# A change to a kernel

A Trainium2 kernel in Tile for eight cores. Each change is traced through the code before it is run; then its result is given, and at the end why.

## The inputs

From the reference program:

~~~python
kernel_name = 'mk_xattn_seq_d1_seqx_r8_9db978'
~~~

The reference program's inputs, by name, type and shape, before any split over the cores:

~~~text
x: bfloat16 [8, 56, 256]
ctx_2048: bfloat16 [8, 1500, 256]
L0_xattn_ln1_scale: bfloat16 [256]
L0_xattn_ln1_offset: bfloat16 [256]
L0_xattn_wq1: bfloat16 [256, 2048]
L0_xattn_bq1: bfloat16 [2048]
L0_xattn_wk1: bfloat16 [256, 2048]
L0_xattn_bk1: bfloat16 [2048]
L0_xattn_wv1: bfloat16 [256, 2048]
L0_xattn_bv1: bfloat16 [2048]
L0_xattn_wo1: bfloat16 [2048, 256]
L0_xattn_bo1: bfloat16 [256]
L0_xattn_bias_k1: bfloat16 [1, 1, 16, 128]
L0_xattn_bias_v1: bfloat16 [1, 1, 16, 128]
L0_xattn_ln2_scale: bfloat16 [256]
L0_xattn_ln2_offset: bfloat16 [256]
L0_xattn_wq2: bfloat16 [256, 2048]
L0_xattn_bq2: bfloat16 [2048]
L0_xattn_wk2: bfloat16 [256, 2048]
L0_xattn_bk2: bfloat16 [2048]
L0_xattn_wv2: bfloat16 [256, 2048]
L0_xattn_bv2: bfloat16 [2048]
L0_xattn_wo2: bfloat16 [2048, 256]
L0_xattn_bo2: bfloat16 [256]
L0_xattn_bias_k2: bfloat16 [1, 1, 16, 128]
L0_xattn_bias_v2: bfloat16 [1, 1, 16, 128]
L0_xattn_ln_mlp_scale: bfloat16 [256]
L0_xattn_ln_mlp_offset: bfloat16 [256]
L0_xattn_w_fc1: bfloat16 [256, 1024]
L0_xattn_b_fc1: bfloat16 [1024]
L0_xattn_w_fc2: bfloat16 [1024, 256]
L0_xattn_b_fc2: bfloat16 [256]
~~~

## The kernel

This version passes the check below.

~~~python
from concourse import mybir
from concourse.masks import make_identity
FP = mybir.dt.float32
BF = mybir.dt.bfloat16
ACTF = mybir.ActivationFunctionType
ALU = mybir.AluOpType
AX = mybir.AxisListType
H = 16
NQ = 28
W = H * NQ
NT = 12
TL = 93
SHIFT = 40.0
SCALE = 128.0 ** -0.5
EPS = 1e-5
def input_shard_spec():
    c = ("core_a", "core_b", "hbm")
    return {"x": (c, None, None), "ctx_2048": (c, None, None)}
class K:
    def __init__(self, tc, ins, outs):
        self.tc, self.nc, self.ins, self.out = tc, tc.nc, ins, outs[0]
    def w(self, name):
        return self.ins["L0_xattn_" + name]
    def load(self):
        nc, cp, ins = self.nc, self.const, self.ins
        self.x_in = cp.tile([56, 256], BF, name="x_in")
        nc.sync.dma_start(out=self.x_in[:], in_=ins["x"][0])
        ctx = ins["ctx_2048"][0]
        self.ctx = cp.tile([128, NT, 256], BF, name="ctx")
        nc.vector.memset(self.ctx[0:1, NT - 1, :], 0.0)
        nc.scalar.dma_start(out=self.ctx[:, 0:11, :], in_=ctx[0:1408, :].rearrange("(p i) d -> p i d", i=11))
        nc.scalar.dma_start(out=self.ctx[1:81, 11, :], in_=ctx[1408:1488, :])
        nc.scalar.dma_start(out=self.ctx[81:93, 11, :], in_=ctx[1488:1500, :])
        self.vec = {}
        rows = {
            "a": [("ln1_scale", 2), ("ln1_offset", 2), ("bq1", 16)],
            "b": [("bk1", 16), ("bias_k1", 16), ("bv1", 16), ("bo1", 2)],
            "c": [("ln2_scale", 2), ("ln2_offset", 2), ("bq2", 16), ("bk2", 16), ("bias_k2", 16), ("bv2", 16), ("bo2", 2)],
            "d": [("ln_mlp_scale", 2), ("ln_mlp_offset", 2), ("b_fc1", 8), ("b_fc2", 2)],
        }
        self.rowt = {}
        def vecs(grp):
            n = sum(r for _, r in rows[grp])
            t = cp.tile([n, 128], BF, name="vr_" + grp)
            o = 0
            for nm, r in rows[grp]:
                src = self.w(nm)
                if nm.startswith("bias"):
                    s = src[0, 0]
                else:
                    s = src.rearrange("(r p) -> r p", p=128)
                nc.gpsimd.dma_start(out=t[o:o + r, :], in_=s)
                o += r
            self.rowt[grp] = (t, n)
        def brow(L):
            bv = cp.tile([1, 2048], BF, name=f"bvr{L}")
            bb = cp.tile([1, 2048], BF, name=f"bbr{L}")
            nc.gpsimd.dma_start(out=bv[:], in_=self.w(f"bv{L}")[None, :])
            nc.gpsimd.dma_start(out=bb[:], in_=self.w(f"bias_v{L}")[0].rearrange("a h k -> a (h k)"))
            return bv, bb
        self.rows = rows
        vecs("a")
        vecs("b")
        self.br = {1: brow(1)}
        self.wt = {}
        def wqk(nm, half):
            t = cp.tile([128, 2, 1024], BF, name=f"{nm}_{half}")
            nc.sync.dma_start(out=t[:], in_=self.w(nm).rearrange("(a p) n -> p a n", p=128)[:, :, half * 1024:(half + 1) * 1024])
            self.wt[nm, half] = t
        def wo(nm):
            t = cp.tile([128, H, 256], BF, name=nm)
            nc.sync.dma_start(out=t[:], in_=self.w(nm).rearrange("(h p) n -> p h n", p=128))
            self.wt[nm] = t
        wqk("wk1", 0)
        wqk("wq1", 0)
        wqk("wk1", 1)
        wqk("wq1", 1)
        for half in range(2):
            wqk("wk2", half)
        for half in range(2):
            wqk("wv1", half)
        wo("wo1")
        for half in range(2):
            wqk("wq2", half)
        for half in range(2):
            wqk("wv2", half)
        wo("wo2")
        vecs("c")
        self.br[2] = brow(2)
        vecs("d")
        t = cp.tile([128, 2, 1024], BF, name="w_fc1")
        nc.sync.dma_start(out=t[:], in_=self.w("w_fc1").rearrange("(a p) n -> p a n", p=128))
        self.wt["w_fc1"] = t
        t = cp.tile([128, 8, 256], BF, name="w_fc2")
        nc.sync.dma_start(out=t[:], in_=self.w("w_fc2").rearrange("(h p) n -> p h n", p=128))
        self.wt["w_fc2"] = t
    def consts(self):
        nc, cp = self.nc, self.const
        self.idb = cp.tile([128, 128], BF, name="idb")
        make_identity(nc, self.idb[:])
        self.idf = cp.tile([128, 128], FP, name="idf")
        nc.vector.tensor_copy(self.idf[:], self.idb[:])
        self.ones = cp.tile([128, 128], BF, name="ones")
        nc.vector.memset(self.ones[:], 1.0)
        self.avg = cp.tile([128, 128], FP, name="avg")
        nc.vector.memset(self.avg[:], 1.0 / 256.0)
        self.e0 = cp.tile([128, TL], BF, name="e0")
        nc.vector.memset(self.e0[:], 0.0)
        nc.vector.memset(self.e0[:, 0:1], 1.0)
        self.shift = cp.tile([128, 1], FP, name="shift")
        nc.vector.memset(self.shift[:], -SHIFT)
        self.eps = cp.tile([128, 1], FP, name="eps")
        nc.vector.memset(self.eps[:], EPS)
        self.bvd = {}
        for L in (1, 2):
            t = cp.tile([TL, 2048], BF, name=f"bvd{L}")
            nc.gpsimd.memset(t[:], 0.0)
            self.bvd[L] = t
    def vec_cols(self, grp):
        nc = self.nc
        t, n = self.rowt[grp]
        ps = self.pp.tile([128, 128], BF, name="pj", tag="pj")
        nc.tensor.transpose(ps[:, 0:n], t[:], self.idb[0:n, 0:n])
        c = self.const.tile([128, n], FP, name="vc_" + grp)
        nc.vector.tensor_copy(c[:], ps[:, 0:n])
        o = 0
        for nm, r in self.rows[grp]:
            self.vec[nm] = c[:, o:o + r]
            o += r
    def kb(self, L):
        nc = self.nc
        t = self.const.tile([128, H], FP, name=f"kb{L}")
        nc.vector.tensor_sub(t[:], self.vec[f"bias_k{L}"], self.vec[f"bk{L}"])
        self.vec[f"kb{L}"] = t
        t = self.const.tile([128, H], BF, name=f"bvb{L}")
        nc.vector.tensor_copy(t[:], self.vec[f"bv{L}"])
        self.vec[f"bvb{L}"] = t
        bv, bb = self.br[L]
        nc.gpsimd.tensor_sub(self.bvd[L][0:1, :], bb[:], bv[:])
    def copy(self, eng, o, i):
        if eng == "a":
            self.nc.scalar.copy(o, i)
        else:
            self.nc.vector.tensor_copy(o, i)
    def ctx_transposes(self):
        nc = self.nc
        self.ctxT = [self.const.tile([128, NT, 128], BF, name=f"ctxT{d}") for d in range(2)]
        k = 0
        for i0 in range(0, NT, 4):
            for d in range(2):
                ps = self.pp.tile([128, 4, 128], BF, name="pj", tag="pj")
                for j in range(4):
                    i = i0 + j
                    n = TL if i == NT - 1 else 128
                    nc.tensor.transpose(ps[:, j, 0:n], self.ctx[0:n, i, d * 128:(d + 1) * 128], self.idb[0:n, 0:n])
                e = "av"[k % 2]
                k += 1
                if i0 == 8:
                    self.copy(e, self.ctxT[d][:, 8:11, :], ps[:, 0:3, :])
                    self.copy(e, self.ctxT[d][:, 11, 0:TL], ps[:, 3, 0:TL])
                else:
                    self.copy(e, self.ctxT[d][:, i0:i0 + 4, :], ps[:])
    def wk_alloc(self, L):
        self.wkT = getattr(self, "wkT", {})
        for half in range(2):
            self.wkT[L, half] = self.const.tile([128, 8, 256], BF, name=f"wkT{L}_{half}")
    def wk_group(self, L, hp, eng):
        nc = self.nc
        half, h0 = hp // 4, (hp % 4) * 2
        wk = self.wt[f"wk{L}", half]
        ps = self.pp.tile([128, 2, 2, 128], BF, name="pj", tag="pj")
        for j in range(2):
            for d in range(2):
                nc.tensor.transpose(ps[:, j, d, :], wk[:, d, (h0 + j) * 128:(h0 + j + 1) * 128], self.idb[:])
        self.copy(eng, self.wkT[L, half][:, h0:h0 + 2, :], ps[:].rearrange("p a b c -> p a (b c)"))
    def wout(self, nm, h):
        return self.wt[nm][:, h, :]
    def wcol(self, nm, d, h):
        return self.wt[nm, h // 8][:, d, (h % 8) * 128:(h % 8 + 1) * 128]
    def bo_eff(self, L):
        nc = self.nc
        ps = self.pp.tile([128, 2], FP, name="pj", tag="pj")
        for h in range(H):
            for d in range(2):
                nc.tensor.matmul(ps[:, d:d + 1], lhsT=self.wt[f"wo{L}"][:, h, d * 128:(d + 1) * 128],
                                 rhs=self.vec[f"bvb{L}"][:, h:h + 1], start=(h == 0 and d == 0), stop=(h == H - 1),
                                 skip_group_check=True)
        t = self.const.tile([128, 2], FP, name=f"boe{L}")
        nc.vector.tensor_add(t[:], ps[:], self.vec[f"bo{L}"])
        self.vec[f"boe{L}"] = t
    def new_x(self, g):
        return self.wk.tile([128, 2, 2, NQ], FP, name=f"xs{g}", tag=f"xs{g}", bufs=2)
    def ln(self, g, xs, sc, of, hT):
        nc, wk = self.nc, self.wk
        nc.vector.tensor_mul(xs[:, :, 1, :], xs[:, :, 0, :], xs[:, :, 0, :])
        ps = self.pp.tile([128, 2, NQ], FP, name="pj", tag="pj")
        for d in range(2):
            nc.tensor.matmul(ps[:], lhsT=self.avg[:], rhs=xs[:, d, :, :], start=(d == 0), stop=(d == 1))
        st = wk.tile([128, 2, NQ], FP, name=f"st{g}", tag=f"st{g}")
        nc.vector.tensor_copy(st[:], ps[:])
        m2 = wk.tile([128, NQ], FP, name=f"m2{g}", tag=f"m2{g}")
        nc.vector.tensor_mul(m2[:], st[:, 0, :], st[:, 0, :])
        nc.vector.tensor_sub(m2[:], st[:, 1, :], m2[:])
        rs = wk.tile([128, NQ], FP, name=f"rs{g}", tag=f"rs{g}")
        nc.scalar.activation(rs[:], m2[:], ACTF.Ln, bias=self.eps[:], scale=1.0)
        nc.scalar.activation(rs[:], rs[:], ACTF.Exp, scale=-0.5)
        xc = wk.tile([128, 2, NQ], FP, name=f"xc{g}", tag=f"xc{g}")
        nc.vector.tensor_sub(xc[:], xs[:, :, 0, :], st[:, 0:1, :].to_broadcast([128, 2, NQ]))
        nc.vector.tensor_mul(xc[:], xc[:], rs[:].unsqueeze(1).to_broadcast([128, 2, NQ]))
        for d in range(2):
            nc.vector.tensor_scalar(hT[:, d, :], xc[:, d, :], self.vec[sc][:, d:d + 1], self.vec[of][:, d:d + 1],
                                    op0=ALU.mult, op1=ALU.add)
    def proj_q(self, g, L, hT, qh, qt, hp0, hp1):
        nc = self.nc
        n = hp1 - hp0
        ps = self.pp.tile([128, n, NQ], FP, name="pj", tag="pj")
        for h in range(hp0, hp1):
            for d in range(2):
                nc.tensor.matmul(ps[:, h - hp0, :], lhsT=self.wcol(f"wq{L}", d, h), rhs=hT[:, d, :],
                                 start=(d == 0), stop=(d == 1))
        nc.vector.tensor_tensor(qh[:, hp0:hp1, :], ps[:], self.vec[f"bq{L}"][:, hp0:hp1].unsqueeze(2).to_broadcast([128, n, NQ]), op=ALU.add)
        pts = [self.pp.tile([128, n, NQ], FP, name="pj", tag="pj") for _ in range(2)]
        for d in range(2):
            for h in range(hp0, hp1):
                nc.tensor.matmul(pts[d][:, h - hp0, :], lhsT=self.wkT[L, h // 8][:, h % 8, d * 128:(d + 1) * 128],
                                 rhs=qh[:, h, :], start=True, stop=True)
        self.copy("a", qt[0][:, hp0:hp1, :], pts[0][:])
        self.copy("v", qt[1][:, hp0:hp1, :], pts[1][:])
    def bias_prod(self, g, L, qh):
        t = self.wk.tile([128, H, NQ], BF, name=f"bp{g}", tag=f"bp{g}")
        self.nc.gpsimd.tensor_mul(t[:], qh[:], self.vec[f"kb{L}"][:].unsqueeze(2).to_broadcast([128, H, NQ]))
        return t
    def attend(self, g, L, qt, bp, u, hooks=None):
        nc, wk = self.nc, self.wk
        qf = [q[:].rearrange("p h q -> p (h q)") for q in qt]
        acc = None
        prev = None
        for i in range(NT):
            n = TL if i == NT - 1 else 128
            s = self.ps.tile([128, W], FP, name="s", tag="s")
            nc.tensor.matmul(s[0:n, :], lhsT=self.ctxT[0][:, i, 0:n], rhs=qf[0], start=True, stop=False)
            nc.tensor.matmul(s[0:n, :], lhsT=self.ctxT[1][:, i, 0:n], rhs=qf[1], start=False, stop=(i < NT - 1))
            if i == NT - 1:
                nc.tensor.matmul(s[0:n, :], lhsT=self.e0[:], rhs=bp[:].rearrange("p h q -> p (h q)"), start=False, stop=True)
            p = wk.tile([128, W], BF, name="p", tag="p", bufs=5) if i < NT - 1 else wk.tile([128, W], BF, name="plast", tag=f"pl{g}")
            nc.scalar.activation(p[0:n, :], s[0:n, :], ACTF.Exp, bias=self.shift[0:n, :], scale=SCALE)
            for d in range(2):
                nc.tensor.matmul(u[:, d, 0:W], lhsT=self.ctx[0:n, i, d * 128:(d + 1) * 128], rhs=p[0:n, :],
                                 start=(i == 0), stop=(i == NT - 1))
            if i == 1:
                acc = wk.tile([128, W], FP, name=f"acc{g}", tag=f"acc{g}")
                nc.vector.tensor_add(acc[:], prev[:], p[:])
            elif 1 < i < NT - 2:
                nc.vector.tensor_add(acc[:], acc[:], p[:])
            elif i == NT - 2:
                accb = wk.tile([128, W], BF, name=f"accb{g}", tag=f"accb{g}")
                nc.vector.tensor_add(accb[:], acc[:], p[:])
            prev = p
            if hooks and i in hooks:
                hooks[i]()
        return accb, prev
    def finish(self, g, L, accb, pl, u, xs):
        nc, wk = self.nc, self.wk
        us = [wk.tile([128, H, NQ], BF, name=f"us{d}", tag=f"us{d}{g}") for d in range(2)]
        self.copy("a", us[0][:].rearrange("p h q -> p (h q)"), u[:, 0, 0:W])
        self.copy("v", us[1][:].rearrange("p h q -> p (h q)"), u[:, 1, 0:W])
        lp = self.pp.tile([112, 4], FP, name="pj", tag="pj")
        for j in range(4):
            nc.tensor.matmul(lp[:, j:j + 1], lhsT=accb[:, j * 112:(j + 1) * 112], rhs=self.ones[:, 0:1], start=True, stop=False)
            nc.tensor.matmul(lp[:, j:j + 1], lhsT=pl[0:TL, j * 112:(j + 1) * 112], rhs=self.ones[0:TL, 0:1], start=False, stop=True)
        rl = wk.tile([112, 4], FP, name=f"rl{g}", tag=f"rl{g}")
        nc.vector.reciprocal(rl[:], lp[:])
        dg = wk.tile([112, 4, 112], BF, name=f"dg{g}", tag=f"dg{g}")
        nc.vector.tensor_mul(dg[:], self.idb[0:112, 0:112].unsqueeze(1).to_broadcast([112, 4, 112]),
                             rl[:].unsqueeze(2).to_broadcast([112, 4, 112]))
        rb = self.pp.tile([128, W], FP, name="pj", tag="pj")
        nc.tensor.matmul(rb[:], lhsT=self.ones[0:112, :], rhs=dg[:].rearrange("p a b -> p (a b)"), start=True, stop=True)
        rbs = wk.tile([128, H, NQ], FP, name=f"rbs{g}", tag=f"rbs{g}")
        nc.scalar.copy(rbs[:].rearrange("p h q -> p (h q)"), rb[:])
        cs = wk.tile([128, H, NQ], BF, name=f"cs{g}", tag=f"cs{g}")
        xo = self.pp.tile([128, 2, NQ], FP, name="pj", tag="pj")
        for half in range(2):
            cp = self.pp.tile([128, 8, NQ], FP, name="pj", tag="pj")
            for h in range(half * 8, half * 8 + 8):
                nc.tensor.matmul(cp[:, h % 8, :], lhsT=self.bvd[L][:, h * 128:(h + 1) * 128], rhs=pl[0:TL, h * NQ:(h + 1) * NQ], start=True, stop=False)
                for d in range(2):
                    nc.tensor.matmul(cp[:, h % 8, :], lhsT=self.wcol(f"wv{L}", d, h), rhs=us[d][:, h, :], start=False, stop=(d == 1))
            sl = slice(half * 8, half * 8 + 8)
            nc.vector.tensor_mul(cs[:, sl, :], cp[:], rbs[:, sl, :])
        for h in range(H):
            for d in range(2):
                nc.tensor.matmul(xo[:, d, :], lhsT=self.wt[f"wo{L}"][:, h, d * 128:(d + 1) * 128], rhs=cs[:, h, :],
                                 start=(h == 0 and d == 0), stop=(h == H - 1), skip_group_check=True)
        xn = self.new_x(g)
        xb = wk.tile([128, 2, NQ], FP, name=f"xb{g}", tag=f"xb{g}")
        nc.vector.tensor_add(xb[:], xs[:, :, 0, :], self.vec[f"boe{L}"][:].unsqueeze(2).to_broadcast([128, 2, NQ]))
        nc.vector.tensor_add(xn[:, :, 0, :], xo[:], xb[:])
        return xn
    def body(self):
        tc, nc = self.tc, self.nc
        nc.scalar.preload_act_table_set("natural_log_exp_and_others")
        self.load()
        self.consts()
        xps = self.pp.tile([128, 2, 56], BF, name="pj", tag="pj")
        for d in range(2):
            nc.tensor.transpose(xps[:, d, :], self.x_in[:, d * 128:(d + 1) * 128], self.idb[0:56, 0:56])
        xs = []
        for g in range(2):
            t = self.new_x(g)
            nc.vector.tensor_copy(t[:, :, 0, :], xps[:, :, g * NQ:(g + 1) * NQ])
            xs.append(t)
        self.vec_cols("a")
        hT = [[self.wk.tile([128, 2, NQ], BF, name=f"hT{g}", tag=f"hT{g}") for g in range(2)]]
        for g in range(2):
            self.ln(g, xs[g], "ln1_scale", "ln1_offset", hT[0][g])
        self.wk_alloc(1)
        self.wk_alloc(2)
        def new_q(g):
            qh = self.wk.tile([128, H, NQ], BF, name=f"qh{g}", tag=f"qh{g}")
            qt = [self.wk.tile([128, H, NQ], BF, name=f"qt{g}{d}", tag=f"qt{g}{d}", bufs=2) for d in range(2)]
            return qh, qt
        q = {}
        for g in range(2):
            q[1, g] = new_q(g)
        for hp in range(4):
            self.wk_group(1, hp, "av"[hp % 2])
        for g in range(2):
            self.proj_q(g, 1, hT[0][g], *q[1, g], 0, 8)
        self.ctx_transposes()
        for hp in range(4, 8):
            self.wk_group(1, hp, "av"[hp % 2])
        for g in range(2):
            self.proj_q(g, 1, hT[0][g], *q[1, g], 8, 16)
        self.vec_cols("b")
        self.kb(1)
        bp = {}
        for g in range(2):
            bp[g] = self.bias_prod(g, 1, q[1, g][0])
        def u_tile():
            return self.pu.tile([128, 2, 512], FP, name="u", tag="u")
        def wk2(hp):
            return lambda: self.wk_group(2, hp, "a")
        hooks = {i: wk2(i - 2) for i in range(2, 10)}
        u = u_tile()
        acc, pl = self.attend(0, 1, q[1, 0][1], bp[0], u, hooks)
        self.bo_eff(1)
        self.vec_cols("c")
        self.kb(2)
        def post1(g, acc, pl, u):
            xs[g] = self.finish(g, 1, acc, pl, u, xs[g])
            hT2 = self.wk.tile([128, 2, NQ], BF, name=f"hT{g}", tag=f"hT{g}")
            self.ln(g, xs[g], "ln2_scale", "ln2_offset", hT2)
            q[2, g] = new_q(g)
            self.proj_q(g, 2, hT2, *q[2, g], 0, 8)
            self.proj_q(g, 2, hT2, *q[2, g], 8, 16)
            bp[g] = self.bias_prod(g, 2, q[2, g][0])
        post1(0, acc, pl, u)
        u = u_tile()
        acc, pl = self.attend(1, 1, q[1, 1][1], bp[1], u)
        post1(1, acc, pl, u)
        self.bo_eff(2)
        self.vec_cols("d")
        u = u_tile()
        acc, pl = self.attend(0, 2, q[2, 0][1], bp[0], u)
        h3 = self.wk.tile([128, 2, 56], BF, name="h3")
        xs[0] = self.finish(0, 2, acc, pl, u, xs[0])
        self.ln(0, xs[0], "ln_mlp_scale", "ln_mlp_offset", h3[:, :, 0:NQ])
        u = u_tile()
        acc, pl = self.attend(1, 2, q[2, 1][1], bp[1], u)
        xs[1] = self.finish(1, 2, acc, pl, u, xs[1])
        x3 = self.wk.tile([128, 2, 56], FP, name="x3")
        self.ln(1, xs[1], "ln_mlp_scale", "ln_mlp_offset", h3[:, :, NQ:56])
        for g in range(2):
            nc.gpsimd.tensor_add(x3[:, :, g * NQ:(g + 1) * NQ], xs[g][:, :, 0, :],
                                 self.vec["b_fc2"].unsqueeze(2).to_broadcast([128, 2, NQ]))
        gs = self.wk.tile([128, 8, 56], BF, name="gs")
        gb = self.wk.tile([128, 8, 56], FP, name="gb")
        for half in range(2):
            fp = self.pp.tile([128, 4, 56], FP, name="pj", tag="pj")
            for f in range(half * 4, half * 4 + 4):
                for d in range(2):
                    nc.tensor.matmul(fp[:, f % 4, :], lhsT=self.wt["w_fc1"][:, d, f * 128:(f + 1) * 128], rhs=h3[:, d, :],
                                     start=(d == 0), stop=(d == 1))
            sl = slice(half * 4, half * 4 + 4)
            nc.vector.tensor_tensor(gb[:, sl, :], fp[:], self.vec["b_fc1"][:, sl].unsqueeze(2).to_broadcast([128, 4, 56]), op=ALU.add)
            nc.scalar.activation(gs[:, sl, :], gb[:, sl, :], ACTF.Gelu)
        y = self.pp.tile([56, 256], FP, name="pj", tag="pj")
        for d in range(2):
            nc.tensor.matmul(y[:, d * 128:(d + 1) * 128], lhsT=x3[:, d, :], rhs=self.idf[:], start=(d == 0), stop=False, skip_group_check=True)
        for f in range(8):
            nc.tensor.matmul(y[:], lhsT=gs[:, f, :], rhs=self.wt["w_fc2"][:, f, :], start=False, stop=(f == 7), skip_group_check=True)
        ys = self.wk.tile([56, 256], BF, name="ys")
        nc.vector.tensor_copy(ys[:], y[:])
        every = self.const.tile([56, 8, 256], BF, name="every")
        with tc.collective(replica_groups=[list(range(8))], shared_outs=[every[:]], sems=1) as cc:
            (recv,) = cc.sems
            inc = cc.remote_dma_broadcast_einops(every[:], ys[:], remote_sem=recv, repeat="R p f -> S p R f")
            cc.wait_inc(recv, inc, acquire=[every[:]])
        nc.sync.dma_start(out=self.out.rearrange("b q d -> q b d"), in_=every[:])
def kernel(tc, ins, outs):
    k = K(tc, ins, outs)
    with tc.sbuf_pool(name="const", bufs=1) as k.const, tc.sbuf_pool(name="wk", bufs=1) as k.wk, \
            tc.psum_pool(name="ps", bufs=3) as k.ps, tc.psum_pool(name="pu", bufs=1) as k.pu, \
            tc.psum_pool(name="pp", bufs=3) as k.pp:
        k.body()
~~~

## The check

Each version is built for the chip and then run in the instruction-level simulator with its race detector on. The run must end, and the outputs must be finite and agree with the reference within bounds. A version can fail by a data race, a semaphore race, a deadlock, NaN or inf, wrong values, a read of memory that it has not written, or a refusal by the build. The simulator fills memory that was never written with NaN and refuses most reads of bytes that still belong to an earlier tile. Tile gives a tile its slot at its first write; tiles of one tag take their slots in the order in which the code first writes them, while other ready work may be reordered; a deadlock over slots is found when the kernel is built. The race detector takes semaphore waits and drains, with what follows from them, as order. Queue order serves between TensorE's matmuls and transposes, except in the row-tile case below; on another engine it does not order a compute instruction's write after an earlier compute instruction's read, whatever the distance. It also counts as data races, when nothing orders them, two engines on one PSUM bank and 32-partition quadrant, reads included; two matmuls from different row tiles of one tiling mode into one bank and quadrant; and two Pool instructions in which different Q7 cores both read or both write the same 16 partitions, the cores being counted from each operand's start partition. A wait on an engine's compute instruction covers its earlier compute instructions. Most reads of SBUF or PSUM bytes last written under another tensor's name are refused, padding included.

## Change 1, to the kernel above

~~~diff
--- before.py
+++ after.py
@@ -23,77 +23,74 @@
         return self.ins["L0_xattn_" + name]
     def load(self):
         nc, cp, ins = self.nc, self.const, self.ins
-        self.x_in = cp.tile([56, 256], BF, name="x_in")
-        nc.sync.dma_start(out=self.x_in[:], in_=ins["x"][0])
-        ctx = ins["ctx_2048"][0]
-        self.ctx = cp.tile([128, NT, 256], BF, name="ctx")
-        nc.vector.memset(self.ctx[0:1, NT - 1, :], 0.0)
-        nc.scalar.dma_start(out=self.ctx[:, 0:11, :], in_=ctx[0:1408, :].rearrange("(p i) d -> p i d", i=11))
-        nc.scalar.dma_start(out=self.ctx[1:81, 11, :], in_=ctx[1408:1488, :])
-        nc.scalar.dma_start(out=self.ctx[81:93, 11, :], in_=ctx[1488:1500, :])
-        self.vec = {}
-        rows = {
+        self.vec, self.rowt, self.wt, self.br = {}, {}, {}, {}
+        self.rows = {
             "a": [("ln1_scale", 2), ("ln1_offset", 2), ("bq1", 16)],
             "b": [("bk1", 16), ("bias_k1", 16), ("bv1", 16), ("bo1", 2)],
             "c": [("ln2_scale", 2), ("ln2_offset", 2), ("bq2", 16), ("bk2", 16), ("bias_k2", 16), ("bv2", 16), ("bo2", 2)],
             "d": [("ln_mlp_scale", 2), ("ln_mlp_offset", 2), ("b_fc1", 8), ("b_fc2", 2)],
         }
-        self.rowt = {}
-        def vecs(grp):
-            n = sum(r for _, r in rows[grp])
+        def vecs(grp, eng):
+            n = sum(r for _, r in self.rows[grp])
             t = cp.tile([n, 128], BF, name="vr_" + grp)
             o = 0
-            for nm, r in rows[grp]:
+            for nm, r in self.rows[grp]:
                 src = self.w(nm)
-                if nm.startswith("bias"):
-                    s = src[0, 0]
-                else:
-                    s = src.rearrange("(r p) -> r p", p=128)
-                nc.gpsimd.dma_start(out=t[o:o + r, :], in_=s)
+                s = src[0, 0] if nm.startswith("bias") else src.rearrange("(r p) -> r p", p=128)
+                eng.dma_start(out=t[o:o + r, :], in_=s)
                 o += r
             self.rowt[grp] = (t, n)
-        def brow(L):
+        def brow(L, eng):
             bv = cp.tile([1, 2048], BF, name=f"bvr{L}")
             bb = cp.tile([1, 2048], BF, name=f"bbr{L}")
-            nc.gpsimd.dma_start(out=bv[:], in_=self.w(f"bv{L}")[None, :])
-            nc.gpsimd.dma_start(out=bb[:], in_=self.w(f"bias_v{L}")[0].rearrange("a h k -> a (h k)"))
-            return bv, bb
-        self.rows = rows
-        vecs("a")
-        vecs("b")
-        self.br = {1: brow(1)}
-        self.wt = {}
-        def wqk(nm, half):
+            eng.dma_start(out=bv[:], in_=self.w(f"bv{L}")[None, :])
+            eng.dma_start(out=bb[:], in_=self.w(f"bias_v{L}")[0].rearrange("a h k -> a (h k)"))
+            self.br[L] = (bv, bb)
+        def wqk(nm, half, eng=nc.sync):
             t = cp.tile([128, 2, 1024], BF, name=f"{nm}_{half}")
-            nc.sync.dma_start(out=t[:], in_=self.w(nm).rearrange("(a p) n -> p a n", p=128)[:, :, half * 1024:(half + 1) * 1024])
+            eng.dma_start(out=t[:], in_=self.w(nm).rearrange("(a p) n -> p a n", p=128)[:, :, half * 1024:(half + 1) * 1024])
             self.wt[nm, half] = t
-        def wo(nm):
-            t = cp.tile([128, H, 256], BF, name=nm)
+        def wo(nm, key, h):
+            t = cp.tile([128, h, 256], BF, name=nm)
             nc.sync.dma_start(out=t[:], in_=self.w(nm).rearrange("(h p) n -> p h n", p=128))
-            self.wt[nm] = t
+            self.wt[key] = t
+        ctx = ins["ctx_2048"][0]
+        self.ctx = [cp.tile([128, 4, 256], BF, name=f"ctx{i}") for i in range(3)]
+        nc.vector.memset(self.ctx[2][0:1, 3, :], 0.0)
+        main = ctx[0:1408, :].rearrange("(p i) d -> p i d", i=11)
+        self.x_in = cp.tile([56, 256], BF, name="x_in")
+        nc.sync.dma_start(out=self.x_in[:], in_=ins["x"][0])
+        vecs("a", nc.scalar)
         wqk("wk1", 0)
         wqk("wq1", 0)
+        nc.sync.dma_start(out=self.ctx[0][:], in_=main[:, 0:4, :])
+        nc.sync.dma_start(out=self.ctx[1][:], in_=main[:, 4:8, :])
+        nc.sync.dma_start(out=self.ctx[2][:, 0:3, :], in_=main[:, 8:11, :])
+        nc.sync.dma_start(out=self.ctx[2][1:81, 3, :], in_=ctx[1408:1488, :])
+        nc.sync.dma_start(out=self.ctx[2][81:93, 3, :], in_=ctx[1488:1500, :])
+        vecs("b", nc.gpsimd)
+        brow(1, nc.gpsimd)
         wqk("wk1", 1)
         wqk("wq1", 1)
         for half in range(2):
             wqk("wk2", half)
         for half in range(2):
             wqk("wv1", half)
-        wo("wo1")
+        wo("wo1", "wo1", H)
         for half in range(2):
             wqk("wq2", half)
+        vecs("c", nc.gpsimd)
+        brow(2, nc.gpsimd)
         for half in range(2):
             wqk("wv2", half)
-        wo("wo2")
-        vecs("c")
-        self.br[2] = brow(2)
-        vecs("d")
+        wo("wo2", "wo2", H)
+        vecs("d", nc.gpsimd)
         t = cp.tile([128, 2, 1024], BF, name="w_fc1")
         nc.sync.dma_start(out=t[:], in_=self.w("w_fc1").rearrange("(a p) n -> p a n", p=128))
         self.wt["w_fc1"] = t
-        t = cp.tile([128, 8, 256], BF, name="w_fc2")
-        nc.sync.dma_start(out=t[:], in_=self.w("w_fc2").rearrange("(h p) n -> p h n", p=128))
-        self.wt["w_fc2"] = t
+        wo("w_fc2", "w_fc2", 8)
+    def ctx_t(self, n, i, d):
+        return self.ctx[i // 4][0:n, i % 4, d * 128:(d + 1) * 128]
     def consts(self):
         nc, cp = self.nc, self.const
         self.idb = cp.tile([128, 128], BF, name="idb")
@@ -111,6 +108,8 @@
         nc.vector.memset(self.shift[:], -SHIFT)
         self.eps = cp.tile([128, 1], FP, name="eps")
         nc.vector.memset(self.eps[:], EPS)
+    def consts2(self):
+        nc, cp = self.nc, self.const
         self.bvd = {}
         for L in (1, 2):
             t = cp.tile([TL, 2048], BF, name=f"bvd{L}")
@@ -142,24 +141,22 @@
             self.nc.scalar.copy(o, i)
         else:
             self.nc.vector.tensor_copy(o, i)
-    def ctx_transposes(self):
-        nc = self.nc
-        self.ctxT = [self.const.tile([128, NT, 128], BF, name=f"ctxT{d}") for d in range(2)]
-        k = 0
-        for i0 in range(0, NT, 4):
-            for d in range(2):
-                ps = self.pp.tile([128, 4, 128], BF, name="pj", tag="pj")
-                for j in range(4):
-                    i = i0 + j
-                    n = TL if i == NT - 1 else 128
-                    nc.tensor.transpose(ps[:, j, 0:n], self.ctx[0:n, i, d * 128:(d + 1) * 128], self.idb[0:n, 0:n])
-                e = "av"[k % 2]
-                k += 1
-                if i0 == 8:
-                    self.copy(e, self.ctxT[d][:, 8:11, :], ps[:, 0:3, :])
-                    self.copy(e, self.ctxT[d][:, 11, 0:TL], ps[:, 3, 0:TL])
-                else:
-                    self.copy(e, self.ctxT[d][:, i0:i0 + 4, :], ps[:])
+    def ctx_transposes(self, gi):
+        nc = self.nc
+        if gi == 0:
+            self.ctxT = {(d, k): self.const.tile([128, 4, 128], BF, name=f"ctxT{d}_{k}") for d in range(2) for k in range(3)}
+        for d in range(2):
+            ps = self.pp.tile([128, 4, 128], BF, name="pj", tag="pj")
+            for j in range(4):
+                n = TL if gi * 4 + j == NT - 1 else 128
+                nc.tensor.transpose(ps[:, j, 0:n], self.ctx_t(n, gi * 4 + j, d), self.idb[0:n, 0:n])
+            e = "av"[d]
+            t = self.ctxT[d, gi]
+            if gi == 2:
+                self.copy(e, t[:, 0:3, :], ps[:, 0:3, :])
+                self.copy(e, t[:, 3, 0:TL], ps[:, 3, 0:TL])
+            else:
+                self.copy(e, t[:], ps[:])
     def wk_alloc(self, L):
         self.wkT = getattr(self, "wkT", {})
         for half in range(2):
@@ -226,81 +223,101 @@
                                  rhs=qh[:, h, :], start=True, stop=True)
         self.copy("a", qt[0][:, hp0:hp1, :], pts[0][:])
         self.copy("v", qt[1][:, hp0:hp1, :], pts[1][:])
-    def bias_prod(self, g, L, qh):
-        t = self.wk.tile([128, H, NQ], BF, name=f"bp{g}", tag=f"bp{g}")
-        self.nc.gpsimd.tensor_mul(t[:], qh[:], self.vec[f"kb{L}"][:].unsqueeze(2).to_broadcast([128, H, NQ]))
-        return t
-    def attend(self, g, L, qt, bp, u, hooks=None):
+    def new_bp(self, g):
+        return self.wk.tile([128, H, NQ], BF, name=f"bp{g}", tag=f"bp{g}", bufs=2)
+    def bias_prod(self, L, qh, t, h0, h1):
+        self.nc.gpsimd.tensor_mul(t[:, h0:h1, :], qh[:, h0:h1, :], self.vec[f"kb{L}"][:, h0:h1].unsqueeze(2).to_broadcast([128, h1 - h0, NQ]))
+    def attend(self, g, L, h0, h1, qt, bp, hooks=None):
         nc, wk = self.nc, self.wk
-        qf = [q[:].rearrange("p h q -> p (h q)") for q in qt]
-        acc = None
+        nh = h1 - h0
+        w = nh * NQ
+        whole = w > 256
+        qf = [q[:, h0:h1, :].rearrange("p h q -> p (h q)") for q in qt]
+        if whole:
+            ut = [self.pu.tile([128, 512], FP, name="u", tag="u") for _ in range(2)]
+            u = [t[:, 0:w] for t in ut]
+        else:
+            ut = self.pu.tile([128, 2, 256], FP, name="u", tag="u")
+            u = [ut[:, d, 0:w] for d in range(2)]
+        acc = wk.tile([128, w], FP, name=f"acc{g}", tag=f"acc{g}")
+        accb = wk.tile([128, w], BF, name=f"accb{g}", tag=f"accb{g}")
         prev = None
         for i in range(NT):
             n = TL if i == NT - 1 else 128
-            s = self.ps.tile([128, W], FP, name="s", tag="s")
-            nc.tensor.matmul(s[0:n, :], lhsT=self.ctxT[0][:, i, 0:n], rhs=qf[0], start=True, stop=False)
-            nc.tensor.matmul(s[0:n, :], lhsT=self.ctxT[1][:, i, 0:n], rhs=qf[1], start=False, stop=(i < NT - 1))
+            st = self.ps.tile([128, 512], FP, name="s", tag="s")
+            s = st[0:n, 0:w]
+            for d in range(2):
+                nc.tensor.matmul(s, lhsT=self.ctxT[d, i // 4][:, i % 4, 0:n], rhs=qf[d], start=(d == 0), stop=(d == 1 and i < NT - 1))
             if i == NT - 1:
-                nc.tensor.matmul(s[0:n, :], lhsT=self.e0[:], rhs=bp[:].rearrange("p h q -> p (h q)"), start=False, stop=True)
-            p = wk.tile([128, W], BF, name="p", tag="p", bufs=5) if i < NT - 1 else wk.tile([128, W], BF, name="plast", tag=f"pl{g}")
-            nc.scalar.activation(p[0:n, :], s[0:n, :], ACTF.Exp, bias=self.shift[0:n, :], scale=SCALE)
-            for d in range(2):
-                nc.tensor.matmul(u[:, d, 0:W], lhsT=self.ctx[0:n, i, d * 128:(d + 1) * 128], rhs=p[0:n, :],
-                                 start=(i == 0), stop=(i == NT - 1))
+                nc.tensor.matmul(s, lhsT=self.e0[:], rhs=bp[:, h0:h1, :].rearrange("p h q -> p (h q)"), start=False, stop=True)
+                p = wk.tile([128, w], BF, name="plast", tag="plast", bufs=2)
+            else:
+                p = wk.tile([128, w], BF, name="p", tag="p", bufs=5)
+            nc.scalar.activation(p[0:n, :], s, ACTF.Exp, bias=self.shift[0:n, :], scale=SCALE)
+            for d in range(2):
+                nc.tensor.matmul(u[d], lhsT=self.ctx_t(n, i, d), rhs=p[0:n, :],
+                                 start=(i == 0 and (whole or d == 0)), stop=(i == NT - 1), skip_group_check=not whole)
             if i == 1:
-                acc = wk.tile([128, W], FP, name=f"acc{g}", tag=f"acc{g}")
                 nc.vector.tensor_add(acc[:], prev[:], p[:])
             elif 1 < i < NT - 2:
                 nc.vector.tensor_add(acc[:], acc[:], p[:])
             elif i == NT - 2:
-                accb = wk.tile([128, W], BF, name=f"accb{g}", tag=f"accb{g}")
                 nc.vector.tensor_add(accb[:], acc[:], p[:])
             prev = p
             if hooks and i in hooks:
                 hooks[i]()
-        return accb, prev
-    def finish(self, g, L, accb, pl, u, xs):
+        return accb, prev, u
+    def values(self, g, L, h0, h1, att, cs):
         nc, wk = self.nc, self.wk
-        us = [wk.tile([128, H, NQ], BF, name=f"us{d}", tag=f"us{d}{g}") for d in range(2)]
-        self.copy("a", us[0][:].rearrange("p h q -> p (h q)"), u[:, 0, 0:W])
-        self.copy("v", us[1][:].rearrange("p h q -> p (h q)"), u[:, 1, 0:W])
-        lp = self.pp.tile([112, 4], FP, name="pj", tag="pj")
-        for j in range(4):
+        accb, pl, u = att
+        nh = h1 - h0
+        w = nh * NQ
+        nj = w // 112
+        us = [wk.tile([128, nh, NQ], BF, name=f"us{d}", tag=f"us{d}{g}") for d in range(2)]
+        self.copy("a", us[0][:].rearrange("p h q -> p (h q)"), u[0])
+        self.copy("v", us[1][:].rearrange("p h q -> p (h q)"), u[1])
+        lp = self.pp.tile([112, nj], FP, name="pj", tag="pj")
+        for j in range(nj):
             nc.tensor.matmul(lp[:, j:j + 1], lhsT=accb[:, j * 112:(j + 1) * 112], rhs=self.ones[:, 0:1], start=True, stop=False)
             nc.tensor.matmul(lp[:, j:j + 1], lhsT=pl[0:TL, j * 112:(j + 1) * 112], rhs=self.ones[0:TL, 0:1], start=False, stop=True)
-        rl = wk.tile([112, 4], FP, name=f"rl{g}", tag=f"rl{g}")
+        rl = wk.tile([112, nj], FP, name=f"rl{g}", tag=f"rl{g}")
         nc.vector.reciprocal(rl[:], lp[:])
-        dg = wk.tile([112, 4, 112], BF, name=f"dg{g}", tag=f"dg{g}")
-        nc.vector.tensor_mul(dg[:], self.idb[0:112, 0:112].unsqueeze(1).to_broadcast([112, 4, 112]),
-                             rl[:].unsqueeze(2).to_broadcast([112, 4, 112]))
-        rb = self.pp.tile([128, W], FP, name="pj", tag="pj")
+        dg = wk.tile([112, nj, 112], BF, name=f"dg{g}", tag=f"dg{g}")
+        nc.vector.tensor_mul(dg[:], self.idb[0:112, 0:112].unsqueeze(1).to_broadcast([112, nj, 112]),
+                             rl[:].unsqueeze(2).to_broadcast([112, nj, 112]))
+        rb = self.pp.tile([128, w], FP, name="pj", tag="pj")
         nc.tensor.matmul(rb[:], lhsT=self.ones[0:112, :], rhs=dg[:].rearrange("p a b -> p (a b)"), start=True, stop=True)
-        rbs = wk.tile([128, H, NQ], FP, name=f"rbs{g}", tag=f"rbs{g}")
+        rbs = wk.tile([128, nh, NQ], FP, name=f"rbs{g}", tag=f"rbs{g}")
         nc.scalar.copy(rbs[:].rearrange("p h q -> p (h q)"), rb[:])
-        cs = wk.tile([128, H, NQ], BF, name=f"cs{g}", tag=f"cs{g}")
+        for c0 in range(0, nh, 8):
+            cp = self.pp.tile([128, 8, NQ], FP, name="pj", tag="pj")
+            for j in range(8):
+                k = c0 + j
+                h = h0 + k
+                nc.tensor.matmul(cp[:, j, :], lhsT=self.bvd[L][:, h * 128:(h + 1) * 128], rhs=pl[0:TL, k * NQ:(k + 1) * NQ], start=True, stop=False)
+                for d in range(2):
+                    nc.tensor.matmul(cp[:, j, :], lhsT=self.wcol(f"wv{L}", d, h), rhs=us[d][:, k, :], start=False, stop=(d == 1))
+            nc.vector.tensor_mul(cs[:, h0 + c0:h0 + c0 + 8, :], cp[:], rbs[:, c0:c0 + 8, :])
+    def new_cs(self, g):
+        return self.wk.tile([128, H, NQ], BF, name=f"cs{g}", tag=f"cs{g}")
+    def residual(self, g, L, cs, xs):
+        nc, wk = self.nc, self.wk
+        xb = wk.tile([128, 2, NQ], FP, name=f"xb{g}", tag=f"xb{g}")
+        nc.gpsimd.tensor_add(xb[:], xs[:, :, 0, :], self.vec[f"boe{L}"][:].unsqueeze(2).to_broadcast([128, 2, NQ]))
         xo = self.pp.tile([128, 2, NQ], FP, name="pj", tag="pj")
-        for half in range(2):
-            cp = self.pp.tile([128, 8, NQ], FP, name="pj", tag="pj")
-            for h in range(half * 8, half * 8 + 8):
-                nc.tensor.matmul(cp[:, h % 8, :], lhsT=self.bvd[L][:, h * 128:(h + 1) * 128], rhs=pl[0:TL, h * NQ:(h + 1) * NQ], start=True, stop=False)
-                for d in range(2):
-                    nc.tensor.matmul(cp[:, h % 8, :], lhsT=self.wcol(f"wv{L}", d, h), rhs=us[d][:, h, :], start=False, stop=(d == 1))
-            sl = slice(half * 8, half * 8 + 8)
-            nc.vector.tensor_mul(cs[:, sl, :], cp[:], rbs[:, sl, :])
         for h in range(H):
             for d in range(2):
                 nc.tensor.matmul(xo[:, d, :], lhsT=self.wt[f"wo{L}"][:, h, d * 128:(d + 1) * 128], rhs=cs[:, h, :],
                                  start=(h == 0 and d == 0), stop=(h == H - 1), skip_group_check=True)
         xn = self.new_x(g)
-        xb = wk.tile([128, 2, NQ], FP, name=f"xb{g}", tag=f"xb{g}")
-        nc.vector.tensor_add(xb[:], xs[:, :, 0, :], self.vec[f"boe{L}"][:].unsqueeze(2).to_broadcast([128, 2, NQ]))
         nc.vector.tensor_add(xn[:, :, 0, :], xo[:], xb[:])
         return xn
     def body(self):
         tc, nc = self.tc, self.nc
+        self.consts()
+        self.load()
         nc.scalar.preload_act_table_set("natural_log_exp_and_others")
-        self.load()
-        self.consts()
+        self.consts2()
         xps = self.pp.tile([128, 2, 56], BF, name="pj", tag="pj")
         for d in range(2):
             nc.tensor.transpose(xps[:, d, :], self.x_in[:, d * 128:(d + 1) * 128], self.idb[0:56, 0:56])
@@ -310,64 +327,72 @@
             nc.vector.tensor_copy(t[:, :, 0, :], xps[:, :, g * NQ:(g + 1) * NQ])
             xs.append(t)
         self.vec_cols("a")
-        hT = [[self.wk.tile([128, 2, NQ], BF, name=f"hT{g}", tag=f"hT{g}") for g in range(2)]]
+        hT = [self.wk.tile([128, 2, NQ], BF, name=f"hT{g}", tag=f"hT{g}") for g in range(2)]
         for g in range(2):
-            self.ln(g, xs[g], "ln1_scale", "ln1_offset", hT[0][g])
+            self.ln(g, xs[g], "ln1_scale", "ln1_offset", hT[g])
         self.wk_alloc(1)
         self.wk_alloc(2)
         def new_q(g):
-            qh = self.wk.tile([128, H, NQ], BF, name=f"qh{g}", tag=f"qh{g}")
+            qh = self.wk.tile([128, H, NQ], BF, name=f"qh{g}", tag=f"qh{g}", bufs=2)
             qt = [self.wk.tile([128, H, NQ], BF, name=f"qt{g}{d}", tag=f"qt{g}{d}", bufs=2) for d in range(2)]
             return qh, qt
-        q = {}
-        for g in range(2):
-            q[1, g] = new_q(g)
+        q = {(1, g): new_q(g) for g in range(2)}
         for hp in range(4):
             self.wk_group(1, hp, "av"[hp % 2])
-        for g in range(2):
-            self.proj_q(g, 1, hT[0][g], *q[1, g], 0, 8)
-        self.ctx_transposes()
-        for hp in range(4, 8):
-            self.wk_group(1, hp, "av"[hp % 2])
-        for g in range(2):
-            self.proj_q(g, 1, hT[0][g], *q[1, g], 8, 16)
+        self.proj_q(0, 1, hT[0], *q[1, 0], 0, 8)
+        for gi in range(3):
+            self.ctx_transposes(gi)
         self.vec_cols("b")
         self.kb(1)
-        bp = {}
-        for g in range(2):
-            bp[g] = self.bias_prod(g, 1, q[1, g][0])
-        def u_tile():
-            return self.pu.tile([128, 2, 512], FP, name="u", tag="u")
-        def wk2(hp):
-            return lambda: self.wk_group(2, hp, "a")
-        hooks = {i: wk2(i - 2) for i in range(2, 10)}
-        u = u_tile()
-        acc, pl = self.attend(0, 1, q[1, 0][1], bp[0], u, hooks)
+        bp = {0: self.new_bp(0), 1: self.new_bp(1)}
+        self.bias_prod(1, q[1, 0][0], bp[0], 0, 8)
+        def late(k):
+            def f():
+                if k < 4:
+                    self.wk_group(1, 4 + k, "av"[k % 2])
+                elif k == 4:
+                    self.proj_q(0, 1, hT[0], *q[1, 0], 8, 16)
+                    self.bias_prod(1, q[1, 0][0], bp[0], 8, 16)
+                elif k == 5:
+                    self.proj_q(1, 1, hT[1], *q[1, 1], 0, 8)
+                    self.proj_q(1, 1, hT[1], *q[1, 1], 8, 16)
+                    self.bias_prod(1, q[1, 1][0], bp[1], 0, 16)
+            return f
+        att = self.attend(0, 1, 0, 8, q[1, 0][1], bp[0], {2 + k: late(k) for k in range(6)})
+        cs = self.new_cs(0)
+        hooks = {i: (lambda hp: lambda: self.wk_group(2, hp, "a"))(i - 2) for i in range(2, 10)}
+        att2 = self.attend(0, 1, 8, 16, q[1, 0][1], bp[0], hooks)
+        self.values(0, 1, 0, 8, att, cs)
         self.bo_eff(1)
         self.vec_cols("c")
         self.kb(2)
-        def post1(g, acc, pl, u):
-            xs[g] = self.finish(g, 1, acc, pl, u, xs[g])
+        def post1(g, cs):
+            xs[g] = self.residual(g, 1, cs, xs[g])
             hT2 = self.wk.tile([128, 2, NQ], BF, name=f"hT{g}", tag=f"hT{g}")
             self.ln(g, xs[g], "ln2_scale", "ln2_offset", hT2)
             q[2, g] = new_q(g)
             self.proj_q(g, 2, hT2, *q[2, g], 0, 8)
             self.proj_q(g, 2, hT2, *q[2, g], 8, 16)
-            bp[g] = self.bias_prod(g, 2, q[2, g][0])
-        post1(0, acc, pl, u)
-        u = u_tile()
-        acc, pl = self.attend(1, 1, q[1, 1][1], bp[1], u)
-        post1(1, acc, pl, u)
+            bp[g] = self.new_bp(g)
+            self.bias_prod(2, q[2, g][0], bp[g], 0, 16)
+        self.values(0, 1, 8, 16, att2, cs)
+        post1(0, cs)
+        att = self.attend(1, 1, 0, 16, q[1, 1][1], bp[1])
+        cs = self.new_cs(1)
+        self.values(1, 1, 0, 16, att, cs)
+        post1(1, cs)
         self.bo_eff(2)
         self.vec_cols("d")
-        u = u_tile()
-        acc, pl = self.attend(0, 2, q[2, 0][1], bp[0], u)
+        att = self.attend(0, 2, 0, 16, q[2, 0][1], bp[0])
         h3 = self.wk.tile([128, 2, 56], BF, name="h3")
-        xs[0] = self.finish(0, 2, acc, pl, u, xs[0])
+        cs = self.new_cs(0)
+        self.values(0, 2, 0, 16, att, cs)
+        xs[0] = self.residual(0, 2, cs, xs[0])
         self.ln(0, xs[0], "ln_mlp_scale", "ln_mlp_offset", h3[:, :, 0:NQ])
-        u = u_tile()
-        acc, pl = self.attend(1, 2, q[2, 1][1], bp[1], u)
-        xs[1] = self.finish(1, 2, acc, pl, u, xs[1])
+        att = self.attend(1, 2, 0, 16, q[2, 1][1], bp[1])
+        cs = self.new_cs(1)
+        self.values(1, 2, 0, 16, att, cs)
+        xs[1] = self.residual(1, 2, cs, xs[1])
         x3 = self.wk.tile([128, 2, 56], FP, name="x3")
         self.ln(1, xs[1], "ln_mlp_scale", "ln_mlp_offset", h3[:, :, NQ:56])
         for g in range(2):
~~~

### Trace

1. The hunks, in order.
- load(): `self.ctx` becomes three tiles `ctx0..2` of [128,4,256]. Loads move to the sync queue, `vecs("a")` to scalar, and the `vecs`, `brow` and `wo` helpers take new arguments. New helper `ctx_t(n, i, d)`.
- consts(): the `bvd` memsets move to `consts2`.
- ctx_transposes(gi): six `ctxT{d}_{k}` tiles of [128,4,128].
- `new_bp` has bufs=2 and `bias_prod` takes a head range.
- attend(): head range h0:h1. `s` is a view of [128,512]. Tag "u" is allocated inside attend, as one [128,2,256] tile or two [128,512] tiles. `plast` becomes one tag with bufs=2.
- finish() splits into `values`, `new_cs` and `residual`. `xb` moves to gpsimd.
- body(): consts runs before load, and `qh` has bufs=2. Group 0 of layer 1 attends in halves 0:8 and 8:16. The other three attends use 0:16.
- `kernel(...)` has no hunk, so the pools stay `ps` 3, `pu` 1, `pp` 3.

2. ctx bytes. For i=0, `ctx_t(128,0,d)` reads ctx[0] slot 0. For i=7 it reads ctx[1] slot 3, from `main[:, 4:8, :]`. For i=11 it reads ctx[2][0:93, 3]. Row 0 comes from `memset(self.ctx[2][0:1, 3, :], 0.0)`, rows 1..80 and 81..92 from the two tail DMAs. All 93 rows are written under that name, and 80+12=92 agrees with 1408..1500.

3. ctxT. With gi=2 the copies fill slots 0..2 fully and slot 3 columns 0:93. attend at i=11 reads `[:, 3, 0:n]` with n=93, which is exactly the written width. The unwritten columns 93..127 of `ps[:, 3]` are not copied either.

4. consts before load. Does anything in consts use loaded data? `make_identity`, the memsets and the copy of `idb` use only consts. `consts2` creates `bvd` before `kb(1)` writes row 0. `self.vec`, `rowt`, `wt` and `br` are initialised at the head of load, before `vec_cols("a")`. No name is missing.

5. Half attend, w = 8·28 = 224, so `whole` is False. `ut` is [128,2,256] FP, 2048 bytes, one bank. `u[0]` takes columns 0..223 and `u[1]` 256..479. `start=(i == 0 and (whole or d == 0))` sets start only on the first matmul. Could d=1 accumulate on stale data? The Trainium skill's PSUM page says a first_mm matmul clears the written bits of the whole 2 KiB bank over its quadrants. The d=1 matmul at i=0 therefore overwrites, and later ones add. The sums are sound.

6. Hooks in the first half. i=2..5 write wkT[1,1] groups 4..7, i=6 runs proj_q for heads 8..15 of group 0, and i=7 runs both ranges of group 1. The first half reads only `q[:, 0:8, :]` and `bp[:, 0:8, :]`, both written before it. The second half reads 8:16, produced at i=6. `kb(1)` precedes all three bias products. Nothing is read early.

7. Slot of tag "u", first two attends. The call `self.pu.tile([128, 2, 256], FP, name="u", tag="u")` passes no bufs, and the pool has `tc.psum_pool(name="pu", bufs=1)`. There is one slot, sized to the largest tile under the tag, 2048 bytes here since [128,512] FP is also 2048. The second half's first u matmul must await release of the first half's u. Its last readers are the two `us` copies in `values(0, 1, 0, 8, att, cs)`, written in the code after the second attend. Are those copies stuck behind it? Their inputs are the first half's complete u, and `us0`/`us1` of group 0 are at first use. They are ready without anything from the second half, and ready work may be reordered around the blocked matmul. Meanwhile s, p and the hooks' pj tiles have their own slots. This pair alone need not stop the build, although it hangs on that reordering.

8. Slot of `accb0` and `acc0`, one each. The second half's accb at i=10 needs the lp matmuls of the first half's values, whose inputs are accb, the first plast and ones. `plast` bufs=2 holds both halves. This also resolves by reordering.

9. Whole attend, `self.attend(1, 1, 0, 16, ...)`, w = 448 > 256. Here `ut = [self.pu.tile([128, 512], FP, name="u", tag="u") for _ in range(2)]` makes two tiles of tag "u", call them U0 and U1. Each fills the slot, and the pool holds one. Their first writes are both at i=0: d=0 writes `u[0]` = U0, d=1 writes `u[1]` = U1.
- U0 gets the slot once the previous half's copies release it.
- U1's first write at i=0, d=1 needs the slot, so U0 must be released. Release depends on all of U0's accessors: its matmuls for i=0..11 and `self.copy("a", us[0]..., u[0])` in values.

10. Could U0's chain run ahead to the end, leaving all U1 matmuls for later? Each trip's p tile is read by both d matmuls. Tag "p" has bufs=5. p0 at i=0 is read by the d=1 matmul, which waits for U1. The same holds for p1, p2, p3 and p4. At i=5 the activation must first write p5, needing p0's slot. p0 is released only after its d=1 matmul. So p5 waits on p0, p0 on U1, U1 on the slot, the slot on U0's matmuls at i=5..11, and those on p5. The circle is closed, and no reordering opens it: the p5 write cannot precede p0's release under five slots. Even with more p slots, the order would rest on a full run-ahead; five slots for eleven p tiles excludes it.

11. Is there another source of slots? The before version had a single [128,2,512] tile of two banks for tag "u", for which bufs=1 was enough. After the change the tag is one bank per tile, and the total is 3+1+3 = 7 banks of 8. The `kernel` lines that fix `bufs=1` lie below the last hunk and are untouched. The eighth bank is free but unused.

12. values, remaining. nj = 224/112 = 2 or 448/112 = 4, and lp is [112,nj]. cp is [128,8,28] FP, 896 bytes, one bank. `pl` is indexed by k = h − h0, matching the half-width plast, and `bvd` by the true h. cs columns h0+c0.. cover 0..15 over the two calls. The arithmetic is right.

13. residual. `nc.gpsimd.tensor_add(xb...)` reads xs and boe, both SBUF, so the rule that GpSimd cannot touch PSUM is respected. `boe1` is written by `bo_eff(1)` before `post1(0, cs)`. The xo shared-bank group starts only at h=0, d=0, as the bank-wide clear requires.

14. Weighing. Data coverage, written bits and operands hold up. The fault is the single slot for two simultaneously live accumulators in every full-width attend. It is certain on every schedule, and Tile discovers such a cycle of slot waits while building, before any simulated value exists. The forecast is a deadlock, first met at the group 1, layer 1 attend.

Verdict before the run: it deadlocks (chance of passing: 4 in 100).

### Result

The version deadlocked.

~~~text
concourse.bass_interp.DeadlockException: Deadlock detected!
Tile u_1032 (needed by I-1041, InstMatmult from kernel.py::258) is waiting for a slot of tag 'u' (without tag= or offset=, a tile's tag is its name) of pool 'pu' (bufs=1); all of that tag's slots are held by u_1031.
Tile p_1077 (needed by I-1078, InstActivation from kernel.py::256) is waiting for a slot of tag 'p' (without tag= or offset=, a tile's tag is its name) of pool 'wk' (bufs=5); all of that tag's slots are held by p_1038, p_1045, p_1053, p_1061, p_1069.
Tile s_1098 (needed by I-1099, InstMatmult from kernel.py::250) is waiting for a slot of tag 's' (without tag= or offset=, a tile's tag is its name) of pool 'ps' (bufs=3); all of that tag's slots are held by s_1074, s_1082, s_1090.
If the tiles on a line above must be live at the same time, raise bufs= for their tag or give some of them another tag.
Core 0, ins I-1048, InstMatmult from kernel.py::258 deadlocked waiting for instruction I-1041, InstMatmult from kernel.py::258 to start in instruction I-1048
Core 0, ins I-1056, InstMatmult from kernel.py::258 deadlocked waiting for instruction I-1048, InstMatmult from kernel.py::258 to start in instruction I-1056
Core 0, ins I-1079, InstMatmult from kernel.py::258 deadlocked waiting for instruction I-1078, InstActivation from kernel.py::256 to complete in instruction I-1079
Core 0, ins I-1080, InstMatmult from kernel.py::258 deadlocked waiting for instruction I-1078, InstActivation from kernel.py::256 to complete in instruction I-1080
Core 0, ins I-1081, InstTensorTensor from kernel.py::263 deadlocked waiting for instruction I-1078, InstActivation from kernel.py::256 to complete in instruction I-1081
Core 0, ins I-1086, InstActivation from kernel.py::256 deadlocked waiting for instruction I-1078, InstActivation from kernel.py::256 to start in instruction I-1086
Core 0, ins I-1087, InstMatmult from kernel.py::258 deadlocked waiting for instruction I-1086, Inst
~~~

## Trying a fix

Steps 9 and 10 found it: `u_1032`, needed by I-1041, waits for the one slot of `pu` held by `u_1031`, while `p_1077` waits behind five held p tiles. A full-width attend needs two live u banks; step 11's free eighth bank supplies the second.

~~~diff
--- before.py
+++ after.py
@@ -426,5 +426,5 @@
     k = K(tc, ins, outs)
     with tc.sbuf_pool(name="const", bufs=1) as k.const, tc.sbuf_pool(name="wk", bufs=1) as k.wk, \
-            tc.psum_pool(name="ps", bufs=3) as k.ps, tc.psum_pool(name="pu", bufs=1) as k.pu, \
+            tc.psum_pool(name="ps", bufs=3) as k.ps, tc.psum_pool(name="pu", bufs=2) as k.pu, \
             tc.psum_pool(name="pp", bufs=3) as k.pp:
         k.body()
~~~

With two slots, both full-width accumulators receive their first write at i=0, so each p tile can be released. Each half attend takes one slot. PSUM comes to 3+2+3 = 8 banks, exactly full. The remaining risk is a later fault that the deadlock hid: accb0 has one slot across the two halves, but its lp readers depend on nothing in the second half. That risk looks small. Chance of passing: 88 in 100.

The patched version passed the check.

The run confirms the one-line patch in the simulator; the patched version was not run on a chip. It cures the fault for the check, adds no order, and gives up only the spare PSUM bank. The forecast says of `accb0` that "its lp readers depend on nothing in the second half". In fact their "pj" tile comes after those of that half's hooks. One [128, 2, 512] tile per full-width attend would also serve.

## Why change 1 failed

Tiles of one tag that are live together need that many slots of the pool; the rule comes from the message and the code. Before the change, one [128, 2, 512] tile of two banks held both accumulators, so `bufs=1` on `pu` was enough. The patched pools fill 3+2+3 = 8 banks, all there are.

On a chip. The build stops while the instructions are being ordered, so no program exists and nothing reaches a chip.

The trace in hindsight. The forecast of a deadlock was right. Steps 9 and 10 decided it, and the message repeats their chain.

The recount agrees: half-width and full-width accumulators take 224·4 = 896 and 448·4 = 1792 bytes a partition, so each fits a 2 KiB bank. Eleven p tiles are written before `plast`, and the pools need 7 banks as changed.

The message settles step 7's doubt: the slot is held by the first tile of a full-width pair, so the half-width attends got through the single slot. The pass with `bufs=2` on `pu` does not test that again. It does bear out step 8, since `accb0` still has one slot in the patched version.

To carry over. When a change replaces one multi-bank accumulator tile by several tiles of the same tag, count how many of them are written before the first is released and compare that with the pool's `bufs`, even where the pool line itself is unchanged. Then check whether a rotating input tile, here tag "p" with five slots, needs the blocked accumulator's reads before it can be freed.
